# A change to a kernel

A Trainium2 kernel in raw Bass. Each change is traced through the code before it is run; then its result is given, and at the end why.

## The inputs

From the reference program:

~~~python
kernel_name = 'mk_conv_seq_d2_conv_nhwc256_4ca787'
~~~

The reference program's inputs, by name, type and shape:

~~~text
x: float32 [4, 64, 256, 256]
L0_conv_z: float32 [1, 256, 33]
L0_conv_Xw1: float32 [33, 64]
L0_conv_Xb1: float32 [64]
L0_conv_Xw2: float32 [64, 64]
L0_conv_Xb2: float32 [64]
L0_conv_Xw3: float32 [64, 64]
L0_conv_Xb3: float32 [64]
L0_conv_Xwo: float32 [64, 64]
L0_conv_Xfreq: float32 [1, 64]
L0_conv_Yw1: float32 [33, 64]
L0_conv_Yb1: float32 [64]
L0_conv_Yw2: float32 [64, 64]
L0_conv_Yb2: float32 [64]
L0_conv_Yw3: float32 [64, 64]
L0_conv_Yb3: float32 [64]
L0_conv_Ywo: float32 [64, 64]
L0_conv_Yfreq: float32 [1, 64]
L0_conv_bias: float32 [64]
L1_conv_weights: float32 [64, 256, 256]
L1_conv_gamma: float32 [64]
L1_conv_beta: float32 [64]
~~~

## The kernel

This version passes the check below.

~~~python
import math
from contextlib import ExitStack
import concourse.bass as bass
import numpy as np
from concourse import mybir
F32 = mybir.dt.float32
F32R = mybir.dt.float32r
ALU = mybir.AluOpType
ACT = mybir.ActivationFunctionType
P = 128
BLOCKS = 2
SIDE = P * BLOCKS
EMB = 33
ORDER = 64
PAD = P + SIDE
BN_EPS = 1e-5
COL_ZT, COL_W1 = 0, SIDE
COL_BIAS, COL_FREQ = COL_W1 + P, COL_W1 + P + 3
COL_W2, COL_W3, COL_WO = (COL_FREQ + 1 + i * P for i in range(3))
COL_DECAY = COL_WO + P
COL_CHAN = COL_DECAY + SIDE
ROUND_MAGIC = 1.5 * 2.0 ** 23
TWO_PI_BELOW = float(np.nextafter(np.float32(2.0 * math.pi), np.float32(0.0)))
WARM_FIRST, WARM_LAYER, WARM_TOEPLITZ = 3, 4, 28
UNROLL = 8
LOAD_AHEAD = 4
LAG_T = 1
LAG_W, LAG_U, LAG_Z, LAG_RED = 2, 2, 3, 4
LAG_MEAN = 6
LAG_SPREAD, LAG_NORM = 7, 9
LAG_LOAD_XT, LAG_LOAD_T, LAG_LOAD_W, LAG_LOAD_X = 1, 3, 3, 5
LAG_STORE = LOAD_AHEAD + LAG_NORM + 1
END_STEPS = 1
class Step:
    def __init__(self, body, place):
        self.body, self.place = body, place
    def static(self):
        return isinstance(self.body, int)
    def number(self, offset=0):
        return self.body * UNROLL + (self.place + offset)
    def channel(self, offset=0):
        return self.body * (UNROLL // 2) + (self.place // 2 + offset)
    def trail(self, lag):
        return Step(self.body, self.place - lag)
    def first_of_channel(self):
        return self.place % 2 == 0
    def half(self):
        return self.place % 2
    def slot(self, n):
        return self.place % n
    def ring(self, n):
        return self.place // 2 % n
    def turn(self, n):
        return self.body * (UNROLL // (2 * n)) + (self.place // 2 // n + 1)
def run_steps(engine, pairs, fill, last_lag, stage):
    for s in range(fill):
        stage(Step(s // UNROLL, s % UNROLL))
    with engine.Fori(fill // UNROLL, pairs // UNROLL) as body:
        for place in range(UNROLL):
            stage(Step(body, place))
    for s in range(pairs, pairs + last_lag + 1):
        stage(Step(s // UNROLL, s % UNROLL))
def build(nc, x, xt, wt, params, out):
    CH, IMGS = xt.shape[0], xt.shape[2]
    PAIR = IMGS // 2
    PAIRS = CH * 2
    assert IMGS == 4 and PAIRS % UNROLL == 0
    GROUPS = IMGS * BLOCKS
    XR = 4
    NPARAM = params.shape[1]
    def active(st):
        return not st.static() or 0 <= st.number() < PAIRS
    def starts(st):
        return st.first_of_channel() and active(st)
    def ending(st, count):
        return st.static() and PAIRS - count <= st.number() < PAIRS
    def second_pair(st):
        return st.static() and st.number() == 1
    def wait(eng, sem, st, offset):
        if not st.static() or st.number(offset) > 0:
            eng.wait_ge(sem, st.number(offset))
    def wait_chan(eng, sem, st, offset):
        if not st.static() or st.channel(offset) > 0:
            eng.wait_ge(sem, st.channel(offset))
    with ExitStack() as ctx:
        def sb(name, shape, dt=F32):
            return ctx.enter_context(nc.sbuf_tensor(name, shape, dt))
        def ps(name, shape):
            return ctx.enter_context(nc.psum_tensor(name, shape, F32))
        def sem(name):
            return ctx.enter_context(nc.semaphore(name))
        pad_dram = nc.dram_tensor("filters_padded", [2, CH, PAD], F32, kind="Internal")
        par = sb("par", [P, NPARAM])
        freq_turns = sb("freq_turns", [P, 1])
        ones = sb("ones", [P, P], F32R)
        minus_half = sb("minus_half", [P, 1])
        xt_sb = sb("xt_sb", [P, XR, IMGS, BLOCKS, SIDE])
        x_sb = sb("x_sb", [P, 4, BLOCKS, PAIR, SIDE])
        xh = sb("xh", [P, 4, PAIR, BLOCKS, SIDE], F32R)
        xl = sb("xl", [P, 4, PAIR, BLOCKS, SIDE], F32R)
        toep_whole = sb("toep_whole", [P, XR, 2, SIDE])
        toep = sb("toep", [P, 2, 2, 2, SIDE], F32R)
        uh = sb("uh", [P, 2, BLOCKS, PAIR, SIDE], F32R)
        ul = sb("ul", [P, 2, BLOCKS, PAIR, SIDE], F32R)
        z_sb = sb("z_sb", [P, XR, 2, BLOCKS, PAIR, SIDE])
        out_sb = sb("out_sb", [P, 2, BLOCKS, PAIR, SIDE])
        zh = sb("zh", [P, 2, BLOCKS, PAIR, SIDE], F32R)
        zl = sb("zl", [P, 2, BLOCKS, PAIR, SIDE], F32R)
        w_sb = sb("w_sb", [P, 2, BLOCKS, SIDE])
        wh = sb("wh", [P, 2, BLOCKS, SIDE], F32R)
        wl = sb("wl", [P, 2, BLOCKS, SIDE], F32R)
        products = sb("products", [P, 2, BLOCKS, PAIR, SIDE], mybir.dt.bfloat16)
        red = sb("red", [P, XR, GROUPS])
        stat = sb("stat", [P, XR, GROUPS, 6])
        mv = sb("mv", [P, XR, 2])
        dev = sb("dev", [P, XR, 1])
        moment = sb("moment", [P, XR, 1])
        to_average = sb("to_average", [P, XR, 4], F32R)
        averages = sb("averages", [P, XR, 2])
        veps = sb("veps", [P, XR, 1])
        rstd = sb("rstd", [P, XR, 1])
        gain = sb("gain", [P, XR, 1])
        spacer = sb("spacer", [P, 1])
        centred = sb("centred", [P, XR, GROUPS])
        shift0 = sb("shift0", [P, XR, GROUPS])
        shift = sb("shift", [P, XR, GROUPS])
        early = [z_sb[:, i].rearrange("p c k b w -> p (c k b w)") for i in range(XR)]
        filt = early[2][:, 0:PAD]
        arg, turns, part, hid = (early[3][:, i * SIDE:(i + 1) * SIDE] for i in range(4))
        ps_u = ps("ps_u", [P, BLOCKS, PAIR, SIDE])
        ps_z = ps("ps_z", [P, BLOCKS, PAIR, SIDE])
        ps_c = ps("ps_c", [P, BLOCKS, PAIR, SIDE])
        ps_avg = ps("ps_avg", [P, 4])
        first_landed = sem("first_landed")
        weights_landed = sem("weights_landed")
        rest_landed = sem("rest_landed")
        const_ready = sem("const_ready")
        layer_done = sem("layer_done")
        reduced = sem("reduced")
        hid_ready = sem("hid_ready")
        filt_ready = sem("filt_ready")
        filt_stored = sem("filt_stored")
        xt_landed = [sem(f"xt_landed{i}") for i in range(XR)]
        x_landed = [sem(f"x_landed{i}") for i in range(4)]
        t_landed = [sem(f"t_landed{i}") for i in range(XR)]
        w_landed = [sem(f"w_landed{i}") for i in range(2)]
        th_ready = sem("th_ready")
        tl_ready = sem("tl_ready")
        xh_ready = sem("xh_ready")
        xl_ready = sem("xl_ready")
        wh_ready = sem("wh_ready")
        wl_ready = sem("wl_ready")
        u_done = sem("u_done")
        uh_ready = sem("uh_ready")
        ul_ready = sem("ul_ready")
        y_done = sem("y_done")
        z_ready = sem("z_ready")
        zh_ready = sem("zh_ready")
        zl_ready = sem("zl_ready")
        c_done = sem("c_done")
        bn_ready = sem("bn_ready")
        red_ready = sem("red_ready")
        shifted = sem("shifted")
        mv_ready = sem("mv_ready")
        mean_high = sem("mean_high")
        mean_in = sem("mean_in")
        averaged = sem("averaged")
        averages_ready = sem("averages_ready")
        dev_ready = sem("dev_ready")
        moment_ready = sem("moment_ready")
        moment_high = sem("moment_high")
        moment_in = sem("moment_in")
        veps_ready = sem("veps_ready")
        rstd_ready = sem("rstd_ready")
        gain_ready = sem("gain_ready")
        centred_ready = sem("centred_ready")
        shift0_ready = sem("shift0_ready")
        shift_ready = sem("shift_ready")
        norm_done = sem("norm_done")
        last_done = sem("last_done")
        stored = [sem(f"stored{h}") for h in range(2)]
        def chan_value(kind, st):
            return par[:, bass.ds(st.channel(COL_CHAN + kind * CH), 1)]
        def u_bank(us):
            return ps_c if second_pair(us) else ps_u
        block = ctx.enter_context(nc.Block())
        @block.sync
        def _(sp):
            for start, end, landed in ((0, COL_W2, first_landed), (COL_W2, COL_DECAY, weights_landed),
                                       (COL_DECAY, NPARAM, rest_landed)):
                sp.dma_start(par[:, start:end], params[:, start:end]).then_inc(landed, 16)
            def load_xt(m, slot):
                sp.dma_start(xt_sb[:, slot, :, :, :].rearrange("p b k h -> p (b k h)"),
                             xt[m, :, :, :, :].rearrange("p b k h -> p (b k h)"))\
                    .then_inc(xt_landed[slot], 16)
            def load_x(m, h, slot):
                sp.dma_start(x_sb[:, slot, :, :, :].rearrange("p k b w -> p (k b w)"),
                             x[m, :, h, :, :, :].rearrange("p k b w -> p (k b w)"))\
                    .then_inc(x_landed[slot], 16)
            def load_w(m, slot):
                sp.dma_start(w_sb[:, slot, :, :].rearrange("p k w -> p (k w)"),
                             wt[m, :, :, :].rearrange("p k w -> p (k w)"))\
                    .then_inc(w_landed[slot], 16)
            def load_toeplitz(m, slot):
                src = bass.AP(pad_dram, m * PAD + 1, [[1, P], [CH * PAD, 2], [1, SIDE]])
                sp.dma_start(toep_whole[:, slot, :, :], src).then_inc(t_landed[slot], 16)
            load_xt(0, 0)
            load_w(0, 0)
            load_xt(1, 1)
            sp.wait_ge(filt_ready, 1)
            sp.dma_start(pad_dram[:, :, :].rearrange("f c n -> (f c) n"), filt[:, :])\
                .then_inc(filt_stored, 16)
            sp.wait_ge(filt_stored, 16)
            def stage(st):
                done = st.trail(LAG_STORE)
                if active(done):
                    m, h = done.channel(), done.half()
                    normed = z_sb[:, done.ring(XR), h] if ending(done, 4) else out_sb[:, h]
                    if ending(done, 3):
                        sp.wait_ge(last_done, done.number() - (PAIRS - 3) + 1)
                    else:
                        wait(sp, norm_done, done, 1)
                    sp.dma_start(out[m, :, h, :, :, :].rearrange("p k b w -> p (k b w)"),
                                 normed.rearrange("p k b w -> p (k b w)"))\
                        .then_inc(stored[h], 16)
                ts = st.trail(LAG_LOAD_T)
                if starts(ts):
                    wait(sp, u_done, ts, -2 * XR + 2)
                    load_toeplitz(ts.channel(), ts.ring(XR))
                ws = st.trail(LAG_LOAD_W)
                if starts(ws) and not (ws.static() and ws.channel() < 1):
                    wait_chan(sp, wl_ready, ws, -1)
                    load_w(ws.channel(), ws.ring(2))
                xs = st.trail(LAG_LOAD_X)
                if active(xs):
                    wait(sp, z_ready, xs, -3)
                    load_x(xs.channel(), xs.half(), xs.slot(4))
                ts = st.trail(LAG_LOAD_XT)
                if starts(ts) and not (ts.static() and ts.channel() < 2):
                    wait(sp, u_done, ts, -2 * XR + 2)
                    load_xt(ts.channel(), ts.ring(XR))
            run_steps(sp, PAIRS, 2 * UNROLL, LAG_STORE, stage)
            for h in range(2):
                sp.wait_ge(stored[h], 16 * CH)
        @block.gpsimd
        def _(pool):
            nc.gpsimd.memset(filt[:, 0:P], 0.0).then_inc(const_ready, 1)
            nc.gpsimd.memset(ones[:, :].bitcast(F32), 1.0 / P).then_inc(const_ready, 1)
            nc.gpsimd.memset(minus_half[:, :], -0.5).then_inc(const_ready, 1)
            nc.gpsimd.memset(to_average[:, :, :].bitcast(F32), 0.0).then_inc(const_ready, 1)
            pool.wait_ge(const_ready, 4)
            def stage(st):
                co = st.trail(LAG_NORM)
                if starts(co):
                    r = co.ring(XR)
                    wait_chan(pool, veps_ready, co, 2)
                    nc.gpsimd.tensor_tensor(rstd[:, r], veps[:, r], minus_half[:, :], ALU.pow)\
                        .then_inc(rstd_ready, 1)
                    wait_chan(pool, rstd_ready, co, 1)
                    nc.gpsimd.tensor_tensor(gain[:, r], rstd[:, r], chan_value(1, co), ALU.mult)\
                        .then_inc(gain_ready, 1)
                    wait_chan(pool, averages_ready, co, 1 + ending(co, 4) + ending(co, 2))
                    nc.gpsimd.tensor_tensor(centred[:, r], red[:, r],
                                            averages[:, r, 0:1].broadcast_to([P, GROUPS]), ALU.subtract)\
                        .then_inc(centred_ready, 1)
                    wait_chan(pool, gain_ready, co, 1)
                    wait_chan(pool, centred_ready, co, 1)
                    nc.gpsimd.tensor_tensor(shift0[:, r], centred[:, r],
                                            gain[:, r].broadcast_to([P, GROUPS]), ALU.mult)\
                        .then_inc(shift0_ready, 1)
                    wait_chan(pool, shift0_ready, co, 1)
                    nc.gpsimd.tensor_tensor(shift[:, r], shift0[:, r],
                                            chan_value(2, co).broadcast_to([P, GROUPS]), ALU.add)\
                        .then_inc(shift_ready, 1)
                if active(st):
                    wait(pool, xh_ready, st, 1)
                    r, h = st.ring(XR), st.half()
                    nc.gpsimd.tensor_tensor(xl[:, st.slot(4)], xt_sb[:, r, PAIR * h:PAIR * (h + 1)],
                                            xh[:, st.slot(4)].bitcast(F32), ALU.subtract)\
                        .then_inc(xl_ready, 1)
                ws = st.trail(LAG_W)
                if starts(ws):
                    r = ws.ring(2)
                    wait_chan(pool, wh_ready, ws, 1)
                    nc.gpsimd.tensor_tensor(wl[:, r], w_sb[:, r], wh[:, r].bitcast(F32),
                                            ALU.subtract).then_inc(wl_ready, 1)
                zs = st.trail(LAG_Z)
                if active(zs) and not ending(zs, 2):
                    wait(pool, zh_ready, zs, 1)
                    r, h = zs.ring(XR), zs.half()
                    nc.gpsimd.tensor_tensor(zl[:, zs.slot(2)], z_sb[:, r, h],
                                            zh[:, zs.slot(2)].bitcast(F32), ALU.subtract)\
                        .then_inc(zl_ready, 1)
            run_steps(pool, PAIRS, 2 * UNROLL, LAG_NORM + 1, stage)
        @block.scalar
        def _(act):
            for layer in range(3):
                act.wait_ge(reduced, 3 * layer + 4)
                nc.scalar.activation(hid[:, :], part[:, :], ACT.Sin, scale=TWO_PI_BELOW)\
                    .then_inc(hid_ready, 1)
            def stage(st):
                if active(st):
                    r, h = st.ring(XR), st.half()
                    if h == 0:
                        act.wait_ge(xt_landed[r], st.turn(XR) * 16)
                    wait(act, u_done, st, -3)
                    nc.scalar.activation(xh[:, st.slot(4)], xt_sb[:, r, PAIR * h:PAIR * (h + 1)],
                                         ACT.Copy).then_inc(xh_ready, 1)
                ts = st.trail(LAG_T)
                if starts(ts):
                    r = ts.ring(XR)
                    act.wait_ge(t_landed[r], ts.turn(XR) * 16)
                    wait(act, y_done, ts, -2)
                    nc.scalar.activation(toep[:, ts.ring(2), :, 0], toep_whole[:, r], ACT.Copy)\
                        .then_inc(th_ready, 1)
                ws = st.trail(LAG_W)
                if starts(ws):
                    r = ws.ring(2)
                    act.wait_ge(w_landed[r], ws.turn(2) * 16)
                    wait(act, c_done, ws, -2)
                    nc.scalar.activation(wh[:, r], w_sb[:, r], ACT.Copy).then_inc(wh_ready, 1)
                us = st.trail(LAG_U)
                if active(us):
                    wait(act, u_done, us, 1)
                    wait(act, y_done, us, -1)
                    nc.scalar.activation(uh[:, us.slot(2)], u_bank(us)[:, :, :, :], ACT.Copy)\
                        .then_inc(uh_ready, 1)
                no = st.trail(LAG_NORM)
                if active(no) and not ending(no, 3):
                    if no.first_of_channel():
                        wait_chan(act, shift_ready, no, 1)
                    r, h = no.ring(XR), no.half()
                    to = out_sb[:, h]
                    if ending(no, 4):
                        to = z_sb[:, r, h]
                    elif not no.static() or no.channel() > 0:
                        act.wait_ge(stored[h], no.channel() * 16)
                    for k in range(BLOCKS):
                        for b in range(PAIR):
                            g = (h * BLOCKS + k) * PAIR + b
                            last = nc.scalar.activation(to[:, k, b], z_sb[:, r, h, k, b], ACT.Identity,
                                                        bias=shift[:, r, g:g + 1], scale=gain[:, r])
                    last.then_inc(norm_done, 1)
                zs = st.trail(LAG_Z)
                if active(zs):
                    wait(act, z_ready, zs, 1)
                    wait(act, c_done, zs, -1)
                    r, h = zs.ring(XR), zs.half()
                    nc.scalar.activation(zh[:, zs.slot(2)], z_sb[:, r, h],
                                         ACT.Copy).then_inc(zh_ready, 1)
            run_steps(act, PAIRS, 2 * UNROLL, LAG_NORM, stage)
        @block.tensor
        def _(pe):
            def mm(o, a, b, start, stop):
                return nc.tensor.matmul(o, a, b, start=start, stop=stop)
            def keep_warm(count):
                for _ in range(count):
                    mm(ps_c[:, 0], ones[:, :], ones[:, :].unsqueeze(1).broadcast_to([P, SIDE * PAIR // P, P]), True, True)
            pe.wait_ge(const_ready, 4)
            keep_warm(WARM_FIRST)
            pe.wait_ge(first_landed, 16)
            mm(ps_u[:, 0, 0, :], par[0:EMB, COL_W1:COL_W1 + P], par[0:EMB, COL_ZT:COL_ZT + SIDE],
               True, True).then_inc(layer_done, 1)
            pe.wait_ge(weights_landed, 16)
            for layer, col in enumerate((COL_W2, COL_W3, COL_WO)):
                keep_warm(WARM_LAYER)
                pe.wait_ge(hid_ready, layer + 1)
                mm(ps_u[:, 0, 0, :], par[:, col:col + P], hid[:, :], True, True).then_inc(layer_done, 1)
            pe.wait_ge(filt_ready, 1)
            keep_warm(WARM_TOEPLITZ)
            def product_y(zs):
                wait(pe, ul_ready, zs, 1)
                wait(pe, z_ready, zs, 0)
                s, t = zs.slot(2), zs.ring(2)
                for a in range(BLOCKS):
                    for h in range(a + 1):
                        cols = slice(P * (a - h), P * (a - h + 1))
                        t_h, t_l = toep[:, t, 0, 0, cols], toep[:, t, 0, 1, cols]
                        mm(ps_z[:, a], t_h, uh[:, s, h], h == 0, False)
                        mm(ps_z[:, a], t_h, ul[:, s, h], False, False)
                        last = mm(ps_z[:, a], t_l, uh[:, s, h], False, h == a)
                last.then_inc(y_done, 1)
            def product_c(cs, bank):
                wait_chan(pe, wl_ready, cs, 1)
                wait(pe, zl_ready, cs, 1)
                s, w = cs.slot(2), cs.ring(2)
                for a in range(BLOCKS):
                    for k in range(BLOCKS):
                        w_h, w_l = wh[:, w, k, P * a:P * (a + 1)], wl[:, w, k, P * a:P * (a + 1)]
                        mm(bank[:, a], w_h, zh[:, s, k], k == 0, False)
                        mm(bank[:, a], w_h, zl[:, s, k], False, False)
                        last = mm(bank[:, a], w_l, zh[:, s, k], False, k == BLOCKS - 1)
                last.then_inc(c_done, 1)
            def average(slot):
                mm(ps_avg[:, :], ones[:, :], to_average[:, slot], True, True).then_inc(averaged, 1)
            def stage(st):
                us = st.trail(LAG_U)
                if active(us):
                    r, t = us.ring(XR), us.ring(2)
                    if us.first_of_channel():
                        wait_chan(pe, tl_ready, us, 1)
                    wait(pe, xl_ready, us, 1)
                    if not second_pair(us):
                        wait(pe, ul_ready, us, 0)
                    s = us.slot(4)
                    for h in range(BLOCKS):
                        rows = slice(P * h, P * (h + 1))
                        for b in range(PAIR):
                            o = u_bank(us)[:, h, b, :]
                            mm(o, xh[:, s, b, 0, rows], toep[:, t, 1, 0, :], True, False)
                            mm(o, xh[:, s, b, 0, rows], toep[:, t, 1, 1, :], False, False)
                            mm(o, xl[:, s, b, 0, rows], toep[:, t, 1, 0, :], False, False)
                            last = mm(o[:, P:SIDE], xt_sb[:, r, PAIR * us.half() + b, 1, rows],
                                      toep_whole[:, r, 1, 0:P], False, True)
                    last.then_inc(u_done, 1)
                zs = st.trail(LAG_Z)
                if active(zs):
                    product_y(zs)
                cs = st.trail(LAG_RED)
                if active(cs):
                    wait(pe, red_ready, cs, 0)
                    product_c(cs, ps_c)
                ms = st.trail(LAG_MEAN)
                if starts(ms):
                    wait_chan(pe, mean_in, ms, 1)
                    wait_chan(pe, moment_in, ms, 0)
                    wait_chan(pe, averages_ready, ms, 0)
                    average(ms.ring(XR))
            run_steps(pe, PAIRS, UNROLL, END_STEPS, stage)
            end = [Step(0, i) for i in range(PAIRS - 2, PAIRS)]
            product_y(end[1])
            pe.wait_ge(moment_in, CH - 2)
            pe.wait_ge(averages_ready, CH - 2)
            average((CH - 2) % XR)
            pe.wait_ge(red_ready, PAIRS - 2)
            product_c(end[0], ps_c)
            product_c(end[1], ps_u)
            for i, channel in enumerate((CH - 2, CH - 1)):
                pe.wait_ge(mean_in, channel + 1)
                pe.wait_ge(averages_ready, CH - 1 + 2 * i)
                average(channel % XR)
                pe.wait_ge(moment_in, channel + 1)
                pe.wait_ge(averages_ready, CH + 2 * i)
                average((channel + 1) % XR)
        @block.vector
        def _(dve):
            dve.wait_ge(first_landed, 16)
            nc.vector.tensor_scalar(freq_turns[:, :], par[:, COL_FREQ:COL_FREQ + 1], 1.0 / (2.0 * math.pi),
                                    None, ALU.mult).then_inc(reduced, 1)
            for layer in range(3):
                dve.wait_ge(layer_done, layer + 1)
                dve.wait_ge(reduced, 3 * layer + 1)
                nc.vector.tensor_scalar(arg[:, :], ps_u[:, 0, 0, :],
                                        par[:, COL_BIAS + layer:COL_BIAS + layer + 1],
                                        freq_turns[:, 0:1], ALU.add, ALU.mult).then_inc(reduced, 1)
                dve.wait_ge(reduced, 3 * layer + 2)
                nc.vector.tensor_scalar(turns[:, :], arg[:, :], ROUND_MAGIC, ROUND_MAGIC,
                                        ALU.add, ALU.subtract).then_inc(reduced, 1)
                dve.wait_ge(reduced, 3 * layer + 3)
                if layer > 0:
                    dve.wait_ge(hid_ready, layer)
                nc.vector.tensor_tensor(part[:, :], arg[:, :], turns[:, :], ALU.subtract)\
                    .then_inc(reduced, 1)
            dve.wait_ge(layer_done, 4)
            dve.wait_ge(rest_landed, 16)
            dve.wait_ge(const_ready, 4)
            nc.vector.tensor_tensor(filt[:, P:PAD], ps_u[:, 0, 0, :], par[:, COL_DECAY:COL_DECAY + SIDE],
                                    ALU.mult).then_inc(filt_ready, 1)
            def read_averages(slot):
                nc.vector.tensor_reduce(averages[:, slot].unsqueeze(2),
                                        ps_avg[:, :].rearrange("p (q h) -> p q h", h=2),
                                        mybir.AxisListType.X, ALU.add).then_inc(averages_ready, 1)
            def add_epsilon(slot):
                nc.vector.tensor_scalar(veps[:, (slot - 1) % XR], averages[:, slot, 1:2], BN_EPS, None,
                                        ALU.add).then_inc(veps_ready, 1)
            def second_moment(vs):
                r, after = vs.ring(XR), (vs.ring(XR) + 1) % XR
                nc.vector.tensor_scalar(dev[:, r], mv[:, r, 0:1], averages[:, r, 0:1], None,
                                        ALU.subtract).then_inc(dev_ready, 1)
                wait_chan(dve, dev_ready, vs, 1)
                nc.vector.scalar_tensor_tensor(out=moment[:, r], in0=dev[:, r], scalar=dev[:, r],
                                               in1=mv[:, r, 1:2], op0=ALU.mult, op1=ALU.add)\
                    .then_inc(moment_ready, 1)
                wait_chan(dve, moment_ready, vs, 1)
                nc.vector.tensor_copy(to_average[:, after, 2:3], moment[:, r]).then_inc(moment_high, 1)
                wait_chan(dve, moment_high, vs, 1)
                nc.vector.tensor_tensor(to_average[:, after, 3:4], moment[:, r],
                                        to_average[:, after, 2:3].bitcast(F32), ALU.subtract)\
                    .then_inc(moment_in, 1)
            def mean_of_partition(ms):
                r = ms.ring(XR)
                wait(dve, red_ready, ms, 2)
                wait(dve, bn_ready, ms, 2)
                means = stat[:, r].rearrange("p g (h s) -> p g h s", h=2)[:, :, :, 1]
                nc.vector.tensor_tensor(
                    means, means,
                    red[:, r].unsqueeze(2).broadcast_to([P, GROUPS, 2]),
                    ALU.add).then_inc(shifted, 1)
                wait_chan(dve, shifted, ms, 1)
                nc.vector.memset(spacer[:, :], 0.0)
                nc.vector.bn_aggr(mv[:, r], stat[:, r].rearrange("p g s -> p (g s)"))\
                    .then_inc(mv_ready, 1)
                wait_chan(dve, mv_ready, ms, 1)
                nc.vector.tensor_copy(to_average[:, r, 0:1], mv[:, r, 0:1]).then_inc(mean_high, 1)
                wait_chan(dve, mean_high, ms, 1)
                nc.vector.tensor_tensor(to_average[:, r, 1:2], mv[:, r, 0:1],
                                        to_average[:, r, 0:1].bitcast(F32), ALU.subtract)\
                    .then_inc(mean_in, 1)
            def whole_z(zs):
                r, h = zs.ring(XR), zs.half()
                dve.wait_ge(x_landed[zs.slot(4)], zs.turn(2) * 16)
                wait(dve, norm_done, zs, 1 - 2 * XR)
                wait(dve, y_done, zs, 1)
                nc.vector.scalar_tensor_tensor(
                    out=z_sb[:, r, h].rearrange("p k b w -> p (k b w)"),
                    in0=x_sb[:, zs.slot(4)].rearrange("p k b w -> p (k b w)"),
                    scalar=chan_value(0, zs), in1=ps_z[:, :, :, :].rearrange("p k b w -> p (k b w)"),
                    op0=ALU.mult, op1=ALU.add).then_inc(z_ready, 1)
            def low_z(zs):
                wait(dve, zh_ready, zs, 1)
                wait(dve, zl_ready, zs, 0)
                nc.vector.tensor_tensor(zl[:, zs.slot(2)], z_sb[:, zs.ring(XR), zs.half()],
                                        zh[:, zs.slot(2)].bitcast(F32), ALU.subtract)\
                    .then_inc(zl_ready, 1)
            def reduce_rows(cs, bank):
                r, h = cs.ring(XR), cs.half()
                wait(dve, c_done, cs, 1)
                for k in range(BLOCKS):
                    for b in range(PAIR):
                        g = (h * BLOCKS + k) * PAIR + b
                        last = nc.vector.tensor_tensor_reduce(
                            products[:, cs.slot(2), k, b], z_sb[:, r, h, k, b], bank[:, k, b],
                            1.0 / math.sqrt(SIDE), 0.0, ALU.mult, ALU.add, red[:, r, g:g + 1])
                last.then_inc(red_ready, 1)
            def statistics(zs):
                wait(dve, z_ready, zs, 1)
                r, h = zs.ring(XR), zs.half()
                for k in range(BLOCKS):
                    for b in range(PAIR):
                        last = nc.vector.bn_stats(stat[:, r, (h * BLOCKS + k) * PAIR + b],
                                                  z_sb[:, r, h, k, b])
                last.then_inc(bn_ready, 1)
            def stage(st):
                vs = st.trail(LAG_SPREAD)
                if starts(vs):
                    wait_chan(dve, averaged, vs, 1)
                    read_averages(vs.ring(XR))
                    wait_chan(dve, averages_ready, vs, 1)
                    add_epsilon(vs.ring(XR))
                    second_moment(vs)
                ts = st.trail(LAG_T)
                if starts(ts):
                    t = ts.ring(2)
                    wait_chan(dve, th_ready, ts, 1)
                    nc.vector.tensor_tensor(toep[:, t, :, 1], toep_whole[:, ts.ring(XR)],
                                            toep[:, t, :, 0].bitcast(F32), ALU.subtract)\
                        .then_inc(tl_ready, 1)
                ms = st.trail(LAG_MEAN)
                if starts(ms):
                    mean_of_partition(ms)
                us = st.trail(LAG_U)
                if active(us):
                    wait(dve, uh_ready, us, 1)
                    nc.vector.tensor_tensor(ul[:, us.slot(2)], u_bank(us)[:, :, :, :],
                                            uh[:, us.slot(2)].bitcast(F32), ALU.subtract)\
                        .then_inc(ul_ready, 1)
                zs = st.trail(LAG_Z)
                if active(zs):
                    whole_z(zs)
                cs = st.trail(LAG_RED)
                if active(cs):
                    reduce_rows(cs, ps_c)
                if active(zs) and not ending(zs, 2):
                    statistics(zs)
            run_steps(dve, PAIRS, 2 * UNROLL, END_STEPS, stage)
            end = [Step(0, i) for i in range(PAIRS - 2, PAIRS)]
            before, final = Step(0, PAIRS - 4), Step(0, PAIRS - 2)
            def next_average(count, slot):
                dve.wait_ge(averaged, count)
                read_averages(slot)
                dve.wait_ge(averages_ready, count)
            low_z(end[0])
            whole_z(end[1])
            next_average(CH - 1, before.ring(XR))
            add_epsilon(before.ring(XR))
            statistics(end[0])
            low_z(end[1])
            reduce_rows(end[0], ps_c)
            mean_of_partition(before)
            statistics(end[1])
            next_average(CH, before.ring(XR))
            second_moment(before)
            reduce_rows(end[1], ps_u)
            next_average(CH + 1, final.ring(XR))
            add_epsilon(final.ring(XR))
            mean_of_partition(final)
            next_average(CH + 2, final.ring(XR))
            second_moment(final)
            next_average(CH + 3, CH % XR)
            add_epsilon(CH % XR)
            for i in range(PAIRS - 3, PAIRS):
                r, h = i // 2 % XR, i % 2
                dve.wait_ge(shift_ready, i // 2 + 1)
                for k in range(BLOCKS):
                    for b in range(PAIR):
                        g = (h * BLOCKS + k) * PAIR + b
                        rows = z_sb[:, r, h, k, b]
                        last = nc.vector.tensor_scalar(rows, rows, gain[:, r], shift[:, r, g:g + 1],
                                                       ALU.mult, ALU.add)
                last.then_inc(last_done, 1)
def decay_rows(channels):
    t = np.linspace(0.0, 1.0, SIDE).astype(np.float32)
    deltas = np.linspace(math.log(0.01) / 1.5, math.log(0.01) / 0.3, channels).astype(np.float32)
    decay = np.exp((-t[None, :] * np.abs(deltas)[:, None]).astype(np.float32))
    return np.concatenate([decay, decay / np.float32(2 * SIDE)]).astype(np.float32)
def kernel(**inputs):
    import concourse.bacc as bacc
    from concourse.bass_utils import run_bass_kernel_spmd
    a = {k: np.asarray(v) for k, v in inputs.items()}
    x = a["x"]
    imgs, ch = x.shape[:2]
    x_in = np.ascontiguousarray(
        x.reshape(2, imgs // 2, ch, BLOCKS, P, SIDE).transpose(2, 4, 0, 3, 1, 5))
    xt_in = np.ascontiguousarray(
        x.reshape(imgs, ch, BLOCKS, P, BLOCKS, P)[:, :, :, ::-1, :, ::-1].transpose(1, 5, 0, 4, 2, 3)
    ).reshape(ch, P, imgs, BLOCKS, SIDE)
    wt_in = np.ascontiguousarray(
        a["L1_conv_weights"].reshape(ch, SIDE, BLOCKS, P).transpose(0, 3, 2, 1))
    params = np.zeros((P, COL_CHAN + 3 * ch), np.float32)
    params[0:EMB, COL_ZT:COL_ZT + SIDE] = a["L0_conv_z"][0].T
    params[0:EMB, COL_W1:COL_W1 + ORDER] = a["L0_conv_Xw1"]
    params[0:EMB, COL_W1 + ORDER:COL_W1 + P] = a["L0_conv_Yw1"]
    for col, name in ((COL_W2, "w2"), (COL_W3, "w3"), (COL_WO, "wo")):
        params[0:ORDER, col:col + ORDER] = a["L0_conv_X" + name]
        params[ORDER:P, col + ORDER:col + P] = a["L0_conv_Y" + name]
    for i, name in enumerate(("b1", "b2", "b3", "freq")):
        params[0:ORDER, COL_BIAS + i] = a["L0_conv_X" + name].reshape(-1)
        params[ORDER:P, COL_BIAS + i] = a["L0_conv_Y" + name].reshape(-1)
    params[:, COL_DECAY:COL_DECAY + SIDE] = decay_rows(ch)
    for i, name in enumerate(("L0_conv_bias", "L1_conv_gamma", "L1_conv_beta")):
        params[:, COL_CHAN + i * ch:COL_CHAN + (i + 1) * ch] = a[name][None, :]
    arrays = {"x_in": x_in, "xt_in": xt_in, "wt_in": wt_in, "params_in": params}
    nc = bacc.Bacc("TRN2", target_bir_lowering=False, num_devices=1)
    args = [nc.dram_tensor(n, v.shape, mybir.dt.from_np(v.dtype), kind="ExternalInput").ap()
            for n, v in arrays.items()]
    out = nc.dram_tensor("out", x_in.shape, F32, kind="ExternalOutput").ap()
    build(nc, *args, out)
    r = run_bass_kernel_spmd(nc, [arrays], core_ids=[0])
    y = r.results[0]["out"]
    return np.ascontiguousarray(y.transpose(2, 4, 0, 3, 1, 5)).reshape(x.shape)
~~~

## The check

Each version is built for the chip and then run in the instruction-level simulator with its race detector on. The run must end, and the outputs must be finite and agree with the reference within bounds. A version can fail by a data race, a semaphore race, a deadlock, NaN or inf, wrong values, a read of memory that it has not written, or a refusal by the build. The simulator fills memory that was never written with NaN and refuses most reads of bytes that still belong to an earlier tile.

## Change 1, to the kernel above

~~~diff
--- before.py
+++ after.py
@@ -21,7 +21,7 @@
 COL_CHAN = COL_DECAY + SIDE
 ROUND_MAGIC = 1.5 * 2.0 ** 23
 TWO_PI_BELOW = float(np.nextafter(np.float32(2.0 * math.pi), np.float32(0.0)))
-WARM_FIRST, WARM_LAYER, WARM_TOEPLITZ = 3, 4, 28
+WARM_FIRST, WARM_LAYER, WARM_TOEPLITZ = 3, 3, 28
 UNROLL = 8
 LOAD_AHEAD = 4
 LAG_T = 1
@@ -127,6 +127,7 @@
         early = [z_sb[:, i].rearrange("p c k b w -> p (c k b w)") for i in range(XR)]
         filt = early[2][:, 0:PAD]
         arg, turns, part, hid = (early[3][:, i * SIDE:(i + 1) * SIDE] for i in range(4))
+        HALVES = [slice(P * i, P * (i + 1)) for i in range(2)]
         ps_u = ps("ps_u", [P, BLOCKS, PAIR, SIDE])
         ps_z = ps("ps_z", [P, BLOCKS, PAIR, SIDE])
         ps_c = ps("ps_c", [P, BLOCKS, PAIR, SIDE])
@@ -295,9 +296,10 @@
         @block.scalar
         def _(act):
             for layer in range(3):
-                act.wait_ge(reduced, 3 * layer + 4)
-                nc.scalar.activation(hid[:, :], part[:, :], ACT.Sin, scale=TWO_PI_BELOW)\
-                    .then_inc(hid_ready, 1)
+                for i, half in enumerate(HALVES):
+                    act.wait_ge(reduced, 6 * layer + 6 + i)
+                    nc.scalar.activation(hid[:, half], part[:, half], ACT.Sin, scale=TWO_PI_BELOW)\
+                        .then_inc(hid_ready, 1)
             def stage(st):
                 if active(st):
                     r, h = st.ring(XR), st.half()
@@ -359,13 +361,16 @@
             pe.wait_ge(const_ready, 4)
             keep_warm(WARM_FIRST)
             pe.wait_ge(first_landed, 16)
-            mm(ps_u[:, 0, 0, :], par[0:EMB, COL_W1:COL_W1 + P], par[0:EMB, COL_ZT:COL_ZT + SIDE],
-               True, True).then_inc(layer_done, 1)
+            for half in HALVES:
+                mm(ps_u[:, 0, 0, half], par[0:EMB, COL_W1:COL_W1 + P],
+                   par[0:EMB, COL_ZT + half.start:COL_ZT + half.stop], True, True).then_inc(layer_done, 1)
             pe.wait_ge(weights_landed, 16)
             for layer, col in enumerate((COL_W2, COL_W3, COL_WO)):
                 keep_warm(WARM_LAYER)
-                pe.wait_ge(hid_ready, layer + 1)
-                mm(ps_u[:, 0, 0, :], par[:, col:col + P], hid[:, :], True, True).then_inc(layer_done, 1)
+                for i, half in enumerate(HALVES):
+                    pe.wait_ge(hid_ready, 2 * layer + 1 + i)
+                    mm(ps_u[:, 0, 0, half], par[:, col:col + P], hid[:, half], True, True)\
+                        .then_inc(layer_done, 1)
             pe.wait_ge(filt_ready, 1)
             keep_warm(WARM_TOEPLITZ)
             def product_y(zs):
@@ -448,20 +453,23 @@
             nc.vector.tensor_scalar(freq_turns[:, :], par[:, COL_FREQ:COL_FREQ + 1], 1.0 / (2.0 * math.pi),
                                     None, ALU.mult).then_inc(reduced, 1)
             for layer in range(3):
-                dve.wait_ge(layer_done, layer + 1)
-                dve.wait_ge(reduced, 3 * layer + 1)
-                nc.vector.tensor_scalar(arg[:, :], ps_u[:, 0, 0, :],
-                                        par[:, COL_BIAS + layer:COL_BIAS + layer + 1],
-                                        freq_turns[:, 0:1], ALU.add, ALU.mult).then_inc(reduced, 1)
-                dve.wait_ge(reduced, 3 * layer + 2)
-                nc.vector.tensor_scalar(turns[:, :], arg[:, :], ROUND_MAGIC, ROUND_MAGIC,
-                                        ALU.add, ALU.subtract).then_inc(reduced, 1)
-                dve.wait_ge(reduced, 3 * layer + 3)
-                if layer > 0:
-                    dve.wait_ge(hid_ready, layer)
-                nc.vector.tensor_tensor(part[:, :], arg[:, :], turns[:, :], ALU.subtract)\
-                    .then_inc(reduced, 1)
-            dve.wait_ge(layer_done, 4)
+                for i, half in enumerate(HALVES):
+                    dve.wait_ge(layer_done, 2 * layer + 1 + i)
+                    dve.wait_ge(reduced, 6 * layer + 1 + i)
+                    nc.vector.tensor_scalar(arg[:, half], ps_u[:, 0, 0, half],
+                                            par[:, COL_BIAS + layer:COL_BIAS + layer + 1],
+                                            freq_turns[:, 0:1], ALU.add, ALU.mult).then_inc(reduced, 1)
+                for i, half in enumerate(HALVES):
+                    dve.wait_ge(reduced, 6 * layer + 2 + i)
+                    nc.vector.tensor_scalar(turns[:, half], arg[:, half], ROUND_MAGIC, ROUND_MAGIC,
+                                            ALU.add, ALU.subtract).then_inc(reduced, 1)
+                for i, half in enumerate(HALVES):
+                    dve.wait_ge(reduced, 6 * layer + 4 + i)
+                    if layer > 0:
+                        dve.wait_ge(hid_ready, 2 * layer - 1 + i)
+                    nc.vector.tensor_tensor(part[:, half], arg[:, half], turns[:, half], ALU.subtract)\
+                        .then_inc(reduced, 1)
+            dve.wait_ge(layer_done, 8)
             dve.wait_ge(rest_landed, 16)
             dve.wait_ge(const_ready, 4)
             nc.vector.tensor_tensor(filt[:, P:PAD], ps_u[:, 0, 0, :], par[:, COL_DECAY:COL_DECAY + SIDE],
~~~

### Trace

1. The diff, hunk by hunk.
- Hunk 1: `WARM_LAYER` goes from 4 to 3; one fewer warm-up matmul into `ps_c[:, 0]` per layer.
- Hunk 2: adds `HALVES`, the slices 0:128 and 128:256.
- Hunk 3 (ScalarE): the Sin is split into two activations on `hid[:, half]`, `part[:, half]`; waits on `reduced` become `6 * layer + 6 + i`; `hid_ready` gets two increments per layer.
- Hunk 4 (TensorE): each of the four layer matmuls becomes two, writing `ps_u[:, 0, 0, half]`; `layer_done` gets 8 increments in all; waits on `hid_ready` become `2 * layer + 1 + i`.
- Hunk 5 (VectorE): the `arg`, `turns`, `part` instructions are split by half; new waits on `layer_done`, `reduced`, `hid_ready`; the final wait becomes `layer_done` 8.

2. PSUM geometry. `ps_u` is `[P, BLOCKS, PAIR, SIDE]` = [128, 2, 2, 256] fp32, 1024 values, 4096 bytes per partition. `ps_u[:, 0, 0, 0:128]` is bytes 0..511 and `ps_u[:, 0, 0, 128:256]` is bytes 512..1023. The main loop writes `bank[:, a]` (512 fp32, 2048 bytes) with one matmul, and `product_c(end[1], ps_u)` does so into `ps_u`; one matmul output fits one bank, so `ps_u` starts on a bank boundary. Both halves therefore lie in the first bank of `ps_u`, on all 128 partitions, so all four quadrants.

3. Counting `reduced`. All increments come from VectorE. `freq_turns` gives 1. For layer L: arg half 0 gives 6L+2, arg half 1 6L+3, turns 6L+4 and 6L+5, part 6L+6 and 6L+7. The last layer ends at 19.
- arg half i waits `6L+1+i`: for L=0, i=0 this is `freq_turns` (1). For L=1, i=0 the wait is 7, the part half 1 of layer 0, which covers the earlier readers of `arg`. Reachable.
- turns half i waits `6L+2+i`: 6L+2 is arg half 0 and 6L+3 arg half 1, each the producer of its input.
- part half i waits `6L+4+i`: the matching turns half.
- Sin half i waits `6L+6+i`: 6, 7 for layer 0; 12, 13; 18, 19 for layer 2. Each is the matching part half, and 19 is reached.
The same-engine read-after-write pairs all carry a wait.

4. Counting `hid_ready`. ScalarE gives 2L+1 after half 0 and 2L+2 after half 1, 6 in all. TensorE waits `2 * layer + 1 + i`: 1, 2, then 3, 4, then 5, 6. Each matches the half read. VectorE waits `2 * layer - 1 + i` before overwriting `part[:, half]`: layer 1 waits 1 and 2, layer 2 waits 3 and 4, the previous Sin on that half. These counts agree.

5. Counting `layer_done`. The first pair gives 1 and 2; the W2 pair 3 and 4; W3 5 and 6; WO 7 and 8. VectorE waits `2 * layer + 1 + i`: 1, 2 / 3, 4 / 5, 6, then 8 before the `filt` product. The final read of `ps_u[:, 0, 0, :]` follows both WO matmuls. No wait exceeds what is produced, and the chain matmul, arg, turns, part, Sin, next matmul has no back edge, so no deadlock forms.

6. Is `hid[:, half]` overwritten while a matmul still reads it? Sin of layer 1, half 0, waits `reduced` 12, which follows arg half 0 of layer 1, which waited `layer_done` 3, the W2 matmul that read `hid[:, 0:128]`. Half 1 waits 13, behind arg half 1, behind `layer_done` 4. Ordered through the chain.

7. Is `ps_u` half overwritten before its reader is done? W2 half 0 waits `hid_ready` 1, behind `reduced` 6, which comes after arg half 1 (`reduced` 3, waited on by turns half 1). Both VectorE reads of layer 0 have completed before the next layer's first write. The same holds for W3 (`reduced` 12) and WO (`reduced` 18). This direction is closed by `act.wait_ge(reduced, 6 * layer + 6 + i)`.

8. Does `start=True` on the second half harm the first? The Trainium skill, page "PSUM — Partial Sum Buffer", states that a first matmul clears the written-bits of the whole bank on its quadrants but leaves the data. Every matmul here is `True, True`, nothing accumulates, so half 0 keeps its values after half 1 is written. Values are unaffected by the flags.

9. Can VectorE read half 0 while TensorE writes half 1 of the same bank? First trip:
- TensorE: `for half in HALVES: mm(ps_u[:, 0, 0, half], ...).then_inc(layer_done, 1)`. There is no wait between the two matmuls. Half 0 completes and `layer_done` is 1; half 1 is issued right behind it.
- VectorE, layer 0, i=0: `dve.wait_ge(layer_done, 1)`, `dve.wait_ge(reduced, 1)`, then `tensor_scalar(arg[:, 0:128], ps_u[:, 0, 0, 0:128], ...)`.
- The read waits only for the first matmul. The second matmul waits on nothing that VectorE produces, and the read does not wait for `layer_done` 2. No semaphore orders the two in either direction.
The same skill page states that a TensorE write and a VectorE read on one bank and quadrant collide even at disjoint columns, raise `PSUM_COLLISION`, and that the guard must be by bank and quadrant, not by address. Step 2 puts both accesses in one bank on all four quadrants. In the passing version the read waited on `layer_done` for the single matmul, and the next TensorE write to that bank sat behind `hid_ready`; the split removes that exclusion. This is an unordered PSUM bank conflict.

10. Middle and last trips. Layer 1: arg half 0 waits `layer_done` 3 and `reduced` 7. The W2 half 1 matmul waits `hid_ready` 2, that is Sin half 1, behind `reduced` 7. Neither waits for the other: the read needs Sin half 0 and matmul half 0, the write needs Sin half 1, so they are likely to overlap in time. Layer 2 repeats it with `layer_done` 5 against the W3 half 1 matmul behind `hid_ready` 4. Only the WO pair is safe, through `dve.wait_ge(layer_done, 8)`.

11. Remaining places. `keep_warm` writes `ps_c[:, 0]`, another tensor that no engine reads during the prologue; the lower count changes timing only. Operands: fp32 moving operands `par[0:EMB, 0:128]`, `par[0:EMB, 128:256]` and `hid[:, half]` have 128 columns, outputs 128 fp32, within a bank. `hid` and `part` halves are written before they are read (steps 3 and 4). The semaphores `reduced`, `hid_ready` and `layer_done` each have a single incrementing engine and are not used in the main loop. No memory is added.

12. Weighing. Counts, slot reuse and values close in steps 3 to 8 and 11; no deadlock, semaphore race or unwritten read appears. The one fault is in steps 9 and 10: the VectorE read of `ps_u[:, 0, 0, 0:128]` and the TensorE write of `ps_u[:, 0, 0, 128:256]` share a bank with no ordering, first at layer 0 and again at layers 1 and 2. The bytes are disjoint, so a detector that tracked addresses only would let it through; the Trainium skill does not say how the detector tracks PSUM. The check counts a PSUM bank conflict as a data race, so the forecast is failure by a data race, met in the prologue at the first `arg` instruction.

Verdict before the run: it fails with a data race (chance of passing: 12 in 100).

### Result

The version failed with a data race.

~~~text
PsumBankConflict: PSUM bank conflict (core 0): DVE READ(ps_u) and the earlier PE WRITE(ps_u) both use PSUM bank 0, partitions 0-31, and nothing orders them: the earlier instruction is PE instruction #5 and engine DVE is only synchronized with PE instructions through #4.
Prior Instruction I-1197 :  PE Matmult out=[dt.float32@ps_u_set+128:[[1024, 128], [1, 128]]] in=[dt.float32@par_set+128:[[1220, 33], [1, 128]], dt.float32@par_set+256:[[1220, 33], [1, 128]]] start_tensor_calc=True stop_tensor_calc=True tile_size=(64, 128) tile_position=(0, 0)  update:S[layer_done]++1
Current Instruction I-2042 : DVE TensorScalarPtr wait:S[reduced]>=1 out=[dt.float32@z_sb_set+6144:[[8192, 128], [1, 128]]] in=[dt.float32@ps_u_set:[[1024, 128], [1, 128]], dt.float32@par_set+384:[[1220, 128], [1, 1]], dt.float32@freq_turns_set:[[1, 128], [1, 1]]] op0=AluOpType.add reverse0=False op1=AluOpType.mult reverse1=False apply_transpose=False is_tensor_scalar_addr=False is_scalar_tensor_tensor=False is_tensor_tensor_scan=False negate_second_output=False  update:S[reduced]++1
~~~

## Trying a fix

Step 9 found this fault: I-1197 is the half 1 matmul, `ps_u_set+128`, PE instruction #5; I-2042 is the half 0 `arg` read in bank 0. DVE is synchronized only through #4. Giving each half its own bank of `ps_u` also covers step 10's layers.

~~~diff
--- before.py
+++ after.py
@@ -362,6 +362,6 @@
             keep_warm(WARM_FIRST)
             pe.wait_ge(first_landed, 16)
-            for half in HALVES:
-                mm(ps_u[:, 0, 0, half], par[0:EMB, COL_W1:COL_W1 + P],
+            for i, half in enumerate(HALVES):
+                mm(ps_u[:, i, 0, 0:P], par[0:EMB, COL_W1:COL_W1 + P],
                    par[0:EMB, COL_ZT + half.start:COL_ZT + half.stop], True, True).then_inc(layer_done, 1)
             pe.wait_ge(weights_landed, 16)
@@ -370,5 +370,5 @@
                 for i, half in enumerate(HALVES):
                     pe.wait_ge(hid_ready, 2 * layer + 1 + i)
-                    mm(ps_u[:, 0, 0, half], par[:, col:col + P], hid[:, half], True, True)\
+                    mm(ps_u[:, i, 0, 0:P], par[:, col:col + P], hid[:, half], True, True)\
                         .then_inc(layer_done, 1)
             pe.wait_ge(filt_ready, 1)
@@ -457,5 +457,5 @@
                     dve.wait_ge(layer_done, 2 * layer + 1 + i)
                     dve.wait_ge(reduced, 6 * layer + 1 + i)
-                    nc.vector.tensor_scalar(arg[:, half], ps_u[:, 0, 0, half],
+                    nc.vector.tensor_scalar(arg[:, half], ps_u[:, i, 0, 0:P],
                                             par[:, COL_BIAS + layer:COL_BIAS + layer + 1],
                                             freq_turns[:, 0:1], ALU.add, ALU.mult).then_inc(reduced, 1)
@@ -473,5 +473,6 @@
             dve.wait_ge(rest_landed, 16)
             dve.wait_ge(const_ready, 4)
-            nc.vector.tensor_tensor(filt[:, P:PAD], ps_u[:, 0, 0, :], par[:, COL_DECAY:COL_DECAY + SIDE],
+            nc.vector.tensor_tensor(filt[:, P:PAD].rearrange("p (i n) -> p i n", i=2), ps_u[:, :, 0, 0:P],
+                                    par[:, COL_DECAY:COL_DECAY + SIDE].rearrange("p (i n) -> p i n", i=2),
                                     ALU.mult).then_inc(filt_ready, 1)
             def read_averages(slot):
~~~

Half 0 stays in bank 0 and half 1 moves 2048 bytes on, into bank 1, so each `arg` read shares a bank only with matmuls ordered by `layer_done` and `reduced`. No count or allocation changes. The final product reads both banks after `layer_done` 8, and the main loop still waits for `filt_ready`. The new risk is the three-dimensional view in that product: all three operands have shape [128, 2, 128] in matching order. A pass is expected. Chance of passing: 93 in 100.

The patched version passed the check.

The pass confirms that the check finds no conflict once the halves use two banks, and that values and counts hold; the patched version was not run on a chip. The patch cures the fault: the first `arg` read and the second matmul remain unordered but share no bank. It keeps both halves and their overlap, and gives up only `ps_u`'s second bank, unused in the prologue. One number before the run was wrong: half 1 now starts 2048 bytes after half 0, which is 1536 bytes on from its old place at byte 512.

## Why change 1 failed

The rule comes from the Trainium skill, "PSUM — Partial Sum Buffer": two engines may not touch one bank and quadrant at once, even at disjoint columns. Before the change a single matmul filled the region, its reader waited for it, and the next write sat behind `hid_ready`.

On a chip, per that page, an overlap in time raises `PSUM_COLLISION` and the colliding read mostly returns wrong data (not run).

The trace in hindsight. Step 9 decided the case, on the byte ranges of step 2, and both hold. Step 2 inferred the bank alignment of `ps_u` from other matmuls; the message confirms bank 0. The doubt in step 12 is settled: the detector tracks banks, since it flagged disjoint bytes. The repeats in step 10, `layer_done` 3 against the matmul behind `hid_ready` 2 and `layer_done` 5 against the one behind `hid_ready` 4, follow from the code but are not shown by the run; the patched version lacks them, as its halves use separate banks.

To carry over. When a matmul output is split into column pieces so that a reader can start on the first piece, compute the PSUM bank of each piece. If pieces share a bank and quadrant, check that every access by another engine is ordered against every TensorE write to that bank and quadrant, not only against the write of its own columns.
